# A change to a kernel

A Trainium2 kernel in Tile. Each change is traced through the code before it is run; then its result is given, and at the end why.

## The inputs

From the reference program:

~~~python
kernel_name = 'mk_sandwich_d1_jaxref_r8_e0248d'
_drawn_inputs = setup_inputs
def setup_inputs(seed: int=0):
    np.random.seed(seed)
    _w = jnp.asarray
    def _L0_attn_setup():
        import jax, jax.numpy as jnp
        import numpy as np
        B, T, C = (4, 512, 128)
        key = jax.random.key(seed)
        ks = jax.random.split(key, 6)
        s = 1.0 / np.sqrt(C)
        x = jax.random.normal(ks[0], (B, T, C), dtype=jnp.float32)
        Wi = jax.random.uniform(ks[1], (C, C), jnp.float32, -s, s)
        bi = jax.random.uniform(ks[2], (C,), jnp.float32, -s, s)
        Wr = jax.random.uniform(ks[3], (C, C), jnp.float32, -s, s)
        br = jax.random.uniform(ks[4], (C,), jnp.float32, -s, s)
        cap_lambda = jax.random.uniform(ks[5], (1,), jnp.float32, 0.9, 0.999)
        return {'x': x, 'Wi': Wi, 'bi': bi, 'Wr': Wr, 'br': br, 'cap_lambda': cap_lambda}
    _L0_attn_in = _L0_attn_setup()
    def _L0_ffn_setup():
        import jax, jax.numpy as jnp
        import numpy as np
        E = 32
        K = 4
        H = 128
        I = 96
        ROUTED_SCALING_FACTOR = 1.0
        key = jax.random.key(seed)
        k0, k1, k2, k3, k4, k5 = jax.random.split(key, 6)
        return {'hidden_states': jax.random.normal(k0, (1, 256, H), jnp.float32), 'gate_w': jax.random.normal(k1, (E, H), jnp.float32) * 0.02, 'w1': jax.random.normal(k2, (E, H, I), jnp.float32) * 0.02, 'w3': jax.random.normal(k3, (E, H, I), jnp.float32) * 0.02, 'w2': jax.random.normal(k4, (E, I, H), jnp.float32) * 0.02, 'e_bias': jax.random.normal(k5, (E,), jnp.float32) * 0.02}
    _L0_ffn_in = _L0_ffn_setup()
    _d = {'L0_attn_x': _L0_attn_in['x'], 'L0_attn_Wi': _L0_attn_in['Wi'], 'L0_attn_bi': _L0_attn_in['bi'], 'L0_attn_Wr': _L0_attn_in['Wr'], 'L0_attn_br': _L0_attn_in['br'], 'L0_attn_cap_lambda': _L0_attn_in['cap_lambda'], 'L0_ffn_gate_w': _L0_ffn_in['gate_w'], 'L0_ffn_w1': _L0_ffn_in['w1'], 'L0_ffn_w3': _L0_ffn_in['w3'], 'L0_ffn_w2': _L0_ffn_in['w2'], 'L0_ffn_e_bias': _L0_ffn_in['e_bias']}
    _x0 = _d['L0_attn_x']
    _d['L0_attn_x'] = jax.random.normal(jax.random.fold_in(jax.random.key(seed), 1), (16, 256, 128), dtype=_x0.dtype)
    del _x0
    return _d
def setup_inputs(seed=0):
    import zlib
    import numpy as np
    out = dict(_drawn_inputs(seed))
    spreads = {}
    factors = {'L0_attn_br': 4.451}
    for name, (base, spread) in spreads.items():
        noise = np.random.default_rng([zlib.crc32(name.encode()), seed]).standard_normal(out[name].shape)
        drawn = base * np.exp(spread * noise) if base else spread * noise
        out[name] = jnp.asarray(drawn.astype(out[name].dtype))
    for name, factor in factors.items():
        out[name] = (out[name] * factor).astype(out[name].dtype)
    return out
~~~

## The kernel

This version passes the check below. Lines that stand in the diff are not repeated here, as marked.

~~~python
from contextlib import ExitStack
import concourse.bass as bass
import concourse.tile as tile
from concourse import mybir
from concourse.masks import make_identity
from concourse._compat import with_exitstack
F32 = mybir.dt.float32
BF16 = mybir.dt.bfloat16
I32 = mybir.dt.int32
U32 = mybir.dt.uint32
AF = mybir.ActivationFunctionType
ALU = mybir.AluOpType
AX = mybir.AxisListType
ET = mybir.EngineType
# ... lines 15 to 22 stand in the diff
    tc: tile.TileContext,
    x: bass.AP,
    Wi: bass.AP,
    bi: bass.AP,
    Wr: bass.AP,
    br: bass.AP,
    cap_lambda: bass.AP,
    gate_w: bass.AP,
    w1: bass.AP,
    w3: bass.AP,
    w2: bass.AP,
    e_bias: bass.AP,
    out: bass.AP,
):
    nc = tc.nc
    B, T, C = x.shape
    E, H, I = w1.shape
# ... lines 40 to 63 stand in the diff
    small = ctx.enter_context(tc.tile_pool(name="small", bufs=3))
    blk = ctx.enter_context(tc.tile_pool(name="blk", bufs=3))
    ps_m = ctx.enter_context(tc.tile_pool(name="ps_m", bufs=2, space=bass.MemoryType.PSUM))
    ps_t = ctx.enter_context(tc.tile_pool(name="ps_t", bufs=2, space=bass.MemoryType.PSUM))
    ps_g = ctx.enter_context(tc.tile_pool(name="ps_g", bufs=2, space=bass.MemoryType.PSUM))
    ps_y = ctx.enter_context(tc.tile_pool(name="ps_y", bufs=2, space=bass.MemoryType.PSUM))
# ... lines 70 to 77 stand in the diff
    bi_sb = const.tile([P, 1], F32, name="bi_sb")
    br_sb = const.tile([P, 1], F32, name="br_sb")
    cap = const.tile([P, 1], F32, name="cap")
    eb = const.tile([P, 1, E], F32, name="eb")
    def load_x(c):
        nc.sync.dma_start(
            out=x_all[:, c * TPC : (c + 1) * TPC, :],
            in_=x_rows[:, c * TPC : (c + 1) * TPC, :],
        )
    load_x(0)
    nc.scalar.dma_start(out=wi_in, in_=Wi)
    nc.scalar.dma_start(out=wr_in, in_=Wr)
    nc.scalar.dma_start(out=cap, in_=cap_lambda.partition_broadcast(P))
    nc.scalar.dma_start(out=bi_sb, in_=bi.rearrange("(p o) -> p o", o=1))
# ... lines 92 to 98 stand in the diff
        es = slice(s * E // PIECES, (s + 1) * E // PIECES)
# ... lines 100 to 111 stand in the diff
    nc.gpsimd.affine_select(
        out=before, in_=ones, compare_op=ALU.is_gt, fill=0.0,
        base=0, pattern=[[1, P]], channel_multiplier=-1,
    )
    def iota(name, parts, pattern, base=0, mult=0):
        n = 1
        for _, count in pattern:
            n *= count
        t = const.tile([parts, n], F32, name=name)
        nc.gpsimd.iota(
            t, pattern=pattern, base=base, channel_multiplier=mult,
            allow_small_or_imprecise_dtypes=True,
# ... lines 124 to 140 stand in the diff
    for dst, src, rows in ((wiT, wi_in, P), (wrT, wr_in, P), (gwT, gw_in, E)):
        pt = misc_psum("wT_ps")
        nc.tensor.transpose(pt[:, :rows], src, ident[:rows, :rows])
        nc.scalar.copy(dst, pt[:, :rows])
    decay = const.tile([P, 1], F32, name="decay")
    nabs = const.tile([P, 1], F32, name="nabs")
    nc.vector.tensor_scalar(nabs, cap, -1.0, None, ALU.mult)
    nc.vector.tensor_tensor(nabs, nabs, cap, ALU.min)
    y = const.tile([P, 1], F32, name="y")
    nc.scalar.activation(y, nabs, AF.Exp)
    u = const.tile([P, 1], F32, name="u")
    nc.vector.tensor_scalar(u, y, 1.0, None, ALU.add)
    um1 = const.tile([P, 1], F32, name="um1")
    nc.vector.tensor_scalar(um1, u, 1.0, None, ALU.subtract)
    isz = const.tile([P, 1], F32, name="isz")
    nc.vector.tensor_scalar(isz, um1, 0.0, None, ALU.is_equal)
    lnu = const.tile([P, 1], F32, name="lnu")
    nc.scalar.activation(lnu, u, AF.Ln)
    nc.vector.tensor_tensor(lnu, lnu, isz, ALU.add)
    nc.vector.tensor_tensor(um1, um1, isz, ALU.add)
    nc.vector.reciprocal(um1, um1)
    nc.vector.tensor_tensor(y, y, um1, ALU.mult)
    nc.vector.tensor_tensor(y, y, lnu, ALU.mult)
    nc.vector.tensor_scalar(decay, cap, 0.0, None, ALU.max)
    nc.vector.tensor_tensor(decay, decay, y, ALU.add)
    nc.vector.tensor_scalar(decay, decay, -8.0, None, ALU.mult)
    def layernorm(dst, src, name):
        stats = small.tile([P, TPC, 6], F32, tag="stats", name=f"st_{name}")
        mv = small.tile([P, TPC, 2], F32, tag="mv", name=f"mv_{name}")
        for j in range(TPC):
            nc.vector.bn_stats(stats[:, j, :], src[:, j, :])
        for j in range(TPC):
            nc.vector.bn_aggr(mv[:, j, :], stats[:, j, :])
        rstd = small.tile([P, TPC], F32, tag="rstd", name=f"rs_{name}")
# ... lines 175 to 184 stand in the diff
        pt = misc_psum(f"sw_{name}")
        for j in range(TPC):
# ... lines 187 to 199 stand in the diff
                ins.ins, o.ins.name,
# ... lines 201 to 208 stand in the diff
        xnT = work.tile([P, CH], F32, tag="xnT", name=f"xnT_{c}")
        yield from swap(xnT, xn, f"a{c}")
        gates = []
        for wT, b_sb, n in ((wiT, bi_sb, "i"), (wrT, br_sb, "r")):
            pg = misc_psum(f"p{n}_{c}")
            nc.tensor.matmul(pg, lhsT=wT, rhs=xnT, start=True, stop=True)
            gate = work.tile([P, CH], F32, tag=f"g{n}", name=f"g{n}_{c}")
            nc.scalar.activation(gate, pg, AF.Sigmoid, bias=b_sb)
            gates.append(gate)
        it, rt = gates
        yield
        nc.vector.tensor_tensor(it, it, xnT, ALU.mult)
        at = work.tile([P, CH], F32, tag="at", name=f"at_{c}")
        nc.scalar.activation(at, rt, AF.Exp, scale=decay)
        yield
        root = work.tile([P, CH], F32, tag="root", name=f"root_{c}")
        nc.vector.scalar_tensor_tensor(root, at, -1.0, at, ALU.mult, ALU.mult)
        nc.vector.tensor_scalar(root, root, 1.0, 0.0, ALU.add, ALU.max)
        nc.scalar.activation(root, root, AF.Sqrt)
        yield
        nc.vector.tensor_tensor(root, root, it, ALU.mult)
        hs = work.tile([P, TPC, P], F32, tag="hs", name=f"hs_{c}")
        hs_f = hs.rearrange("d n t -> d (n t)")
        for s in range(SEQS):
            ss = slice(s * T, (s + 1) * T)
            nc.vector.tensor_tensor_scan(
                hs_f[:, ss], at[:, ss], root[:, ss], 0.0, ALU.mult, ALU.add
            )
        yield
        pt = misc_psum(f"back_{c}")
        for j in range(TPC):
            nc.tensor.transpose(pt[:, j * P : (j + 1) * P], hs[:, j, :], ident)
        h1 = work.tile([P, TPC, C], F32, tag="xn", name=f"h1_{c}")
        yield from layernorm(h1, pt.rearrange("p (n c) -> p n c", n=TPC), f"b{c}")
        nc.vector.tensor_tensor(xc, xc, h1, ALU.add)
        yield
        row = work.tile([P, TPC, RW], F32, tag="row", name=f"row_{c}")
        hn = row[:, :, 0:H]
        yield from layernorm(hn, xc, f"c{c}")
        hT = work.tile([P, CH], F32, tag="hT", name=f"hT_{c}")
        yield from swap(hT, hn, f"c{c}")
        pl = misc_psum(f"pl_{c}")
        for j in range(TPC):
            nc.tensor.matmul(
                pl[:, j * E : (j + 1) * E], lhsT=hT[:, j * P : (j + 1) * P], rhs=gwT,
                start=True, stop=True,
            )
# ... lines 256 to 279 stand in the diff
        nc.tensor.matmul(rank[:, 0:TPC, :], lhsT=before, rhs=chose, start=True, stop=False,
                         skip_group_check=True)
        for j in range(TPC - 1):
            nc.tensor.matmul(
                rank[:, j + 1 : TPC, :], lhsT=ones,
                rhs=chose[:, j : j + 1, :].to_broadcast([P, TPC - 1 - j, E]),
                start=False, stop=False, skip_group_check=True,
            )
# ... lines 288 to 347 stand in the diff
        blocks = small.tile([E, 1], F32, tag="blocks", name=f"blocks_{g}")
        nc.vector.tensor_copy(blocks, ni)
        blocks_b = small.tile([E, 1], BF16, tag="blocks_b", name=f"blocks_b_{g}")
        nc.vector.tensor_copy(blocks_b, ni)
        pb = misc_psum(f"first_{g}")
# ... lines 353 to 426 stand in the diff
                pg = ps_g.tile([P, 2, 2 * I], F32, tag="g", name=f"gu_{n_}_{h}")
                for b in range(m):
                    nc.tensor.matmul(
                        pg[:, b, :], lhsT=xT[:, (h + b) * P : (h + b + 1) * P],
                        rhs=w13[:, bass.ds(es[h + b], 1), :].rearrange("h o i -> h (o i)"),
                        start=True, stop=True,
                    )
                nc.scalar.activation(act[:, h : h + m, :], pg[:, :m, 0:I], AF.Silu)
                nc.vector.tensor_tensor(
                    act[:, h : h + m, :], act[:, h : h + m, :], pg[:, :m, I : 2 * I], ALU.mult
                )
            pa = ps_t.tile([P, QB * P], F32, tag="t", name=f"aT_ps_{n_}")
# ... lines 439 to 445 stand in the diff
                    py[:, b, :], lhsT=aT[:, b * P : (b + 1) * P],
                    rhs=w2_sb[:, bass.ds(es[b], 1), :].rearrange("i o h -> i (o h)"),
# ... lines 448 to 506 stand in the diff
]
_OUTS = [((16, 256, 128), "float32")]
def kernel(**inputs):
    import numpy as _np
    import concourse.bacc as _bacc
    import concourse.tile as _tile
    from concourse import mybir as _mybir
    from concourse.bass_utils import run_bass_kernel_spmd as _run
    nc = _bacc.Bacc("TRN2", target_bir_lowering=False, num_devices=1)
    arrays, args = {}, []
    for name in _INS:
        a = _np.ascontiguousarray(inputs[name])
        arrays[f"in_{name}_dram"] = a
        args.append(nc.dram_tensor(f"in_{name}_dram", a.shape, _mybir.dt.from_np(a.dtype), kind="ExternalInput").ap())
    for i, (shape, dtype) in enumerate(_OUTS):
        dt = _mybir.dt.from_np(_np.dtype(dtype))
        args.append(nc.dram_tensor(f"out_{i}_dram", shape, dt, kind="ExternalOutput").ap())
    with _tile.TileContext(nc) as tc:
        tile_gated_scan_then_moe(tc, *args)
    r = _run(nc, [arrays], core_ids=[0])
    got = tuple(r.results[0][f"out_{i}_dram"] for i in range(len(_OUTS)))
    return got[0]
~~~

## The check

Each version is built for the chip and then run in the instruction-level simulator with its race detector on. The run must end, and the outputs must be finite and agree with the reference within bounds. A version can fail by a data race, a semaphore race, a deadlock, NaN or inf, wrong values, a read of memory that it has not written, or a refusal by the build. The simulator fills memory that was never written with NaN and refuses most reads of bytes that still belong to an earlier tile. Tile gives a tile its slot at its first write; tiles of one tag take their slots in the order in which the code first writes them, while other ready work may be reordered; a deadlock over slots is found when the kernel is built. The race detector takes semaphore waits and drains, with what follows from them, as order. Queue order serves between TensorE's matmuls and transposes, except in the row-tile case below; on another engine it does not order a compute instruction's write after an earlier compute instruction's read, whatever the distance. It also counts as data races, when nothing orders them, two engines on one PSUM bank and 32-partition quadrant, reads included; two matmuls from different row tiles of one tiling mode into one bank and quadrant; and two Pool instructions in which different Q7 cores both read or both write the same 16 partitions, the cores being counted from each operand's start partition. A wait on an engine's compute instruction covers its earlier compute instructions. Most reads of SBUF or PSUM bytes last written under another tensor's name are refused, padding included.

## Change 1, to the kernel above

~~~diff
--- before.py
+++ after.py
@@ -15,8 +15,7 @@
 P = 128
 EPS = 1e-5
 K = 4
-NGROUP = 2
-NOWHERE = 1.0e6
+GROUPS = (2, 4, 2)
 @with_exitstack
 def tile_gated_scan_then_moe(
     ctx: ExitStack,
@@ -40,24 +39,25 @@
     N = B * T
     TPC = 4
     CH = TPC * P
-    TG = N // NGROUP
-    NC = TG // CH
-    NT = TG // P
     SEQS = CH // T
-    NB = TG * K // P + E - 1
-    ST = TG + P
-    RW = H + K + 1
+    NG = len(GROUPS)
+    FIRST = [sum(GROUPS[:g]) for g in range(NG)]
+    TG = [CH * n for n in GROUPS]
+    ST = [t + P for t in TG]
+    NB = [t * K // P + E - 1 for t in TG]
+    NBM = max(NB)
+    RW = H + E
     QB = 4
-    assert C == P and H == P and CH % T == 0
+    assert C == P and H == P and CH % T == 0 and sum(GROUPS) * CH == N
     x_rows = x.rearrange("b t c -> (b t) c").rearrange("(n p) c -> p n c", p=P)
     out_rows = out.rearrange("b t c -> (b t) c").rearrange("(n p) c -> p n c", p=P)
     rows_in = [
-        nc.dram_tensor(f"rows_in_{g}", (E * ST + P, RW), F32, kind="Internal").ap()
-        for g in range(NGROUP)
+        nc.dram_tensor(f"rows_in_{g}", (E * ST[g], RW), F32, kind="Internal").ap()
+        for g in range(NG)
     ]
     rows_out = [
-        nc.dram_tensor(f"rows_out_{g}", (K * TG, H), F32, kind="Internal").ap()
-        for g in range(NGROUP)
+        nc.dram_tensor(f"rows_out_{g}", (NB[g] * P, H), F32, kind="Internal").ap()
+        for g in range(NG)
     ]
     const = ctx.enter_context(tc.tile_pool(name="const", bufs=1))
     work = ctx.enter_context(tc.tile_pool(name="work", bufs=2))
@@ -70,8 +70,8 @@
     def misc_psum(name, dtype=F32):
         return ps_m.tile([P, CH], dtype, tag="misc", name=name)
     x_all = const.tile([P, N // P, C], F32, name="x_all")
-    w13 = const.tile([P, E + 1, 2 * I], F32, name="w13")
-    w2_sb = const.tile([I, E + 1, H], F32, name="w2_sb")
+    w13 = const.tile([P, E, 2 * I], F32, name="w13")
+    w2_sb = const.tile([I, E, H], F32, name="w2_sb")
     wi_in = const.tile([P, C], F32, name="wi_in")
     wr_in = const.tile([P, C], F32, name="wr_in")
     gw_in = const.tile([E, H], F32, name="gw_in")
@@ -92,7 +92,9 @@
     nc.scalar.dma_start(out=br_sb, in_=br.rearrange("(p o) -> p o", o=1))
     nc.scalar.dma_start(out=gw_in, in_=gate_w)
     nc.scalar.dma_start(out=eb[:, 0, :], in_=e_bias.partition_broadcast(P))
-    for c in range(1, N // CH):
+    for c in range(1, GROUPS[0]):
+        load_x(c)
+    for c in range(GROUPS[0], FIRST[1] + GROUPS[1]):
         load_x(c)
     PIECES = 4
     for s in range(PIECES):
@@ -100,12 +102,12 @@
         nc.sync.dma_start(out=w13[:, es, 0:I], in_=w1[es].rearrange("e h i -> h e i"))
         nc.sync.dma_start(out=w13[:, es, I : 2 * I], in_=w3[es].rearrange("e h i -> h e i"))
         nc.sync.dma_start(out=w2_sb[:, es, :], in_=w2[es].rearrange("e i h -> i e h"))
+    for c in range(FIRST[2], N // CH):
+        load_x(c)
     ident = const.tile([P, P], F32, name="ident")
     make_identity(nc, ident)
     eps_t = const.tile([P, 1], F32, name="eps_t")
     nc.gpsimd.memset(eps_t, EPS)
-    nc.gpsimd.memset(w13[:, E, :], 0.0)
-    nc.gpsimd.memset(w2_sb[:, E, :], 0.0)
     ones = const.tile([P, P], BF16, name="ones")
     nc.gpsimd.memset(ones, 1.0)
     before = const.tile([P, P], BF16, name="before")
@@ -124,17 +126,19 @@
         )
         return t
     expert_of = iota("expert_of", P, [[1, E]])
-    room_of = iota("room_of", P, [[ST, E]])
-    kth = iota("kth", P, [[TG, K]])
-    token_of = iota("token_of", P, [[P, NT]], mult=1)
-    part_of = iota("part_of", P, [[0, 1]], mult=1)
-    block_of = iota("block_of", E, [[1, NB]])
-    slot_of = iota("slot_of", P, [[P, NB]], mult=1)
-    first_of = iota("first_of", E, [[P, NB]])
-    own_room = iota("own_room", E, [[0, 1]], mult=ST)
-    unused = iota("unused", P, [[0, 1]], base=E * ST, mult=1)
+    room_of = [iota(f"room_of_{g}", P, [[ST[g], E]]) for g in range(NG)]
+    block_of = iota("block_of", E, [[1, NBM]])
+    own_e = iota("own_e", E, [[0, 1]], mult=1)
+    own_room = [iota(f"own_room_{g}", E, [[0, 1]], mult=ST[g]) for g in range(NG)]
+    ones_f = const.tile([E, P], F32, name="ones_f")
+    nc.gpsimd.memset(ones_f, 1.0)
     zeros = const.tile([P, RW], F32, name="zeros")
     nc.gpsimd.memset(zeros, 0.0)
+    NONE = -3.3e38
+    picks = [const.tile([P, TPC, 8], F32, name=f"picks_{i}") for i in range(2)]
+    sels = [const.tile([P, TPC, E + K], F32, name=f"sels_{i}") for i in range(2)]
+    for t in (*picks, *sels):
+        nc.gpsimd.memset(t, NONE)
     wiT = const.tile([P, C], F32, name="wiT")
     wrT = const.tile([P, C], F32, name="wrT")
     gwT = const.tile([P, E], F32, name="gwT")
@@ -175,10 +179,12 @@
         nc.scalar.activation(rstd, mv[:, :, 1], AF.Sqrt, bias=eps_t)
         yield
         nc.vector.reciprocal(rstd, rstd)
-        for j in range(TPC):
-            nc.vector.tensor_scalar(
-                dst[:, j, :], src[:, j, :], mv[:, j, 0:1], rstd[:, j : j + 1],
-                ALU.subtract, ALU.mult,
+        shift = small.tile([P, TPC], F32, tag="shift", name=f"sh_{name}")
+        nc.vector.scalar_tensor_tensor(shift, mv[:, :, 0], -1.0, rstd, ALU.mult, ALU.mult)
+        for j in range(TPC):
+            nc.scalar.activation(
+                dst[:, j, :], src[:, j, :], AF.Identity,
+                bias=shift[:, j : j + 1], scale=rstd[:, j : j + 1],
             )
         yield
     def swap(dst, src, name):
@@ -187,13 +193,16 @@
             nc.tensor.transpose(pt[:, j * P : (j + 1) * P], src[:, j, :], ident)
         nc.scalar.copy(dst, pt)
         yield
-    filled = [const.tile([P, E], F32, name=f"filled_{g}") for g in range(NGROUP)]
-    share = [const.tile([P, NT, K], F32, name=f"share_{g}") for g in range(NGROUP)]
-    sent = [[] for _ in range(NGROUP)]
-    back = [[] for _ in range(NGROUP)]
-    for g in range(NGROUP):
-        nc.gpsimd.tensor_copy(filled[g], room_of)
-        sent[g].append(nc.sync.dma_start(out=rows_in[g][E * ST :, :], in_=zeros))
+    filled = [const.tile([P, E], F32, name=f"filled_{g}") for g in range(NG)]
+    picked = [const.tile([P, TG[g] // P, E], BF16, name=f"picked_{g}") for g in range(NG)]
+    places = [const.tile([P, TG[g] // P, E], F32, name=f"places_{g}") for g in range(NG)]
+    sent = [[] for _ in range(NG)]
+    done = [[] for _ in range(NG)]
+    for g in range(NG):
+        nc.gpsimd.tensor_copy(filled[g], room_of[g])
+    def apart(ins, key):
+        tc.declare_no_dep(ins.ins, group=key, reason="rows of their own")
+        tc.add_to_no_dep_group(key, ins.ins)
     def after(ins, others):
         for o in others:
             tc.add_manual_dep(
@@ -201,8 +210,13 @@
                 mybir.DependencyInfo(mybir.DependencyClass.Sync, mybir.DependencyReason.DATA),
                 reason="rows in DRAM",
             )
+    def highest(rows, spot, name):
+        top = small.tile([P, TPC, 8], F32, tag="top", name=f"hi_{name}")
+        for j in range(TPC):
+            nc.vector.max(top[:, j, :], spot[:, j, :])
+        nc.vector.tensor_scalar(rows, top[:, :, 0:K], 1.0, None, ALU.subtract)
     def mix(g, cg):
-        c = g * NC + cg
+        c = FIRST[g] + cg
         xc = x_all[:, c * TPC : (c + 1) * TPC, :]
         xn = work.tile([P, TPC, C], F32, tag="xn", name=f"xn_{c}")
         yield from layernorm(xn, xc, f"a{c}")
@@ -256,24 +270,20 @@
         scores = small.tile([P, TPC, E], F32, tag="scores", name=f"sc_{c}")
         nc.scalar.activation(scores.rearrange("p n e -> p (n e)"), pl[:, : TPC * E], AF.Sigmoid)
         yield
-        sel = small.tile([P, TPC, E], F32, tag="sel", name=f"sel_{c}")
-        nc.vector.tensor_tensor(sel, scores, eb.to_broadcast([P, TPC, E]), ALU.add)
+        sel, pick = sels[c % 2], picks[c % 2]
+        nc.vector.tensor_tensor(sel[:, :, 0:E], scores, eb.to_broadcast([P, TPC, E]), ALU.add)
         top = small.tile([P, TPC, 8], F32, tag="top", name=f"top_{c}")
-        which = small.tile([P, TPC, 8], U32, tag="which", name=f"which_{c}")
-        for j in range(TPC):
-            nc.vector.max(top[:, j, :], sel[:, j, :])
-        for j in range(TPC):
-            nc.vector.max_index(which[:, j, :], top[:, j, :], sel[:, j, :])
-        hot = work.tile([P, TPC, K, E], F32, tag="hot", name=f"hot_{c}")
-        nc.vector.tensor_tensor(
-            hot,
-            expert_of.unsqueeze(1).unsqueeze(1).to_broadcast([P, TPC, K, E]),
-            which[:, :, 0:K].unsqueeze(3).to_broadcast([P, TPC, K, E]),
-            ALU.is_equal,
-        )
-        chose = small.tile([P, TPC, E], BF16, tag="chose", name=f"chose_{c}")
-        with nc.allow_low_precision("counts of at most one"):
-            nc.vector.tensor_reduce(chose, hot.rearrange("p j k e -> p j e k"), AX.X, ALU.add)
+        for j in range(TPC):
+            nc.vector.max(top[:, j, :], sel[:, j, 0:E])
+        nc.vector.tensor_copy(pick[:, :, 0:K], top[:, :, 0:K])
+        rest = small.tile([P, TPC, E + K], F32, tag="rest", name=f"rest_{c}")
+        for j in range(TPC):
+            nc.vector.match_replace(
+                rest[:, j, :], in_to_replace=pick[:, j, :], in_values=sel[:, j, :],
+                imm_value=3.3e38,
+            )
+        chose = picked[g][:, cg * TPC : (cg + 1) * TPC, :]
+        nc.vector.tensor_tensor(chose, rest[:, :, 0:E], sel[:, :, 0:E], ALU.not_equal)
         yield
         pr = misc_psum(f"rank_{c}")
         rank = pr[:, : (TPC + 1) * E].rearrange("p (j e) -> p j e", e=E)
@@ -288,60 +298,54 @@
         for j in range(TPC):
             nc.tensor.matmul(rank[:, TPC, :], lhsT=ones, rhs=chose[:, j, :],
                              start=False, stop=(j == TPC - 1), skip_group_check=True)
-        place = small.tile([P, TPC, E], F32, tag="place", name=f"place_{c}")
+        comb = small.tile([P, TPC, E], F32, tag="comb", name=f"comb_{c}")
+        nc.vector.tensor_tensor(comb, chose, scores, ALU.mult)
+        total = small.tile([P, TPC, 1], F32, tag="total", name=f"tot_{c}")
+        nc.vector.tensor_reduce(total[:, :, 0], comb, AX.X, ALU.add)
+        nc.vector.reciprocal(total, total)
+        nc.vector.tensor_tensor(
+            row[:, :, H:RW], comb, total.to_broadcast([P, TPC, E]), ALU.mult
+        )
+        place = places[g][:, cg * TPC : (cg + 1) * TPC, :]
         nc.vector.tensor_tensor(
             place, rank[:, 0:TPC, :], filled[g].unsqueeze(1).to_broadcast([P, TPC, E]), ALU.add
         )
         nc.vector.tensor_tensor(filled[g], filled[g], rank[:, TPC, :], ALU.add)
-        yield
-        prod = work.tile([P, TPC, K, E], F32, tag="prod", name=f"prod_{c}")
-        nc.vector.tensor_tensor(
-            prod, hot, place.unsqueeze(2).to_broadcast([P, TPC, K, E]), ALU.mult
-        )
-        nc.vector.tensor_reduce(row[:, :, H : H + K], prod, AX.X, ALU.add)
-        nc.vector.tensor_copy(
-            row[:, :, H + K : RW], token_of[:, cg * TPC : (cg + 1) * TPC].unsqueeze(2)
+        spot = small.tile([P, TPC, E], F32, tag="spot", name=f"spot_{c}")
+        nc.vector.scalar_tensor_tensor(
+            spot.rearrange("p n e -> p (n e)"), place.rearrange("p n e -> p (n e)"), 1.0,
+            chose.rearrange("p n e -> p (n e)"), ALU.add, ALU.mult,
         )
         rows = small.tile([P, TPC, K], I32, tag="rows", name=f"rows_{c}")
-        nc.vector.tensor_copy(rows, row[:, :, H : H + K])
+        highest(rows, spot, c)
         for j in range(TPC):
             for k in range(K):
-                sent[g].append(
-                    nc.gpsimd.indirect_dma_start(
-                        out=rows_in[g],
-                        out_offset=bass.IndirectOffsetOnAxis(ap=rows[:, j, k : k + 1], axis=0),
-                        in_=row[:, j, :], in_offset=None,
-                        bounds_check=E * ST - 1, oob_is_err=False,
-                    )
+                ins = nc.gpsimd.indirect_dma_start(
+                    out=rows_in[g],
+                    out_offset=bass.IndirectOffsetOnAxis(ap=rows[:, j, k : k + 1], axis=0),
+                    in_=row[:, j, :], in_offset=None,
+                    bounds_check=E * ST[g] - 1, oob_is_err=False,
                 )
-        yield
-        wk = small.tile([P, TPC, K], F32, tag="wk", name=f"wk_{c}")
-        nc.vector.tensor_tensor(
-            prod, hot, scores.unsqueeze(2).to_broadcast([P, TPC, K, E]), ALU.mult
-        )
-        nc.vector.tensor_reduce(wk, prod, AX.X, ALU.add)
-        total = small.tile([P, TPC, 1], F32, tag="total", name=f"tot_{c}")
-        nc.vector.tensor_reduce(total[:, :, 0], wk, AX.X, ALU.add)
-        nc.vector.reciprocal(total, total)
-        nc.vector.tensor_tensor(
-            share[g][:, cg * TPC : (cg + 1) * TPC, :], wk, total.to_broadcast([P, TPC, K]),
-            ALU.mult,
-        )
+                apart(ins, f"in_{g}")
+                sent[g].append(ins)
         yield
     def table(g):
+        nb = NB[g]
         ends = const.tile([1, E], I32, name=f"ends_{g}")
         nc.vector.tensor_copy(ends, filled[g][0:1, :])
         for e in range(0, E, 4):
             _, rs = nc.values_load_multi_w_load_instructions(
-                ends[0:1, e : e + 4], engines={ET.SP}, min_val=0, max_val=E * ST - P,
+                ends[0:1, e : e + 4], engines={ET.SP}, min_val=0, max_val=E * ST[g] - P,
                 skip_runtime_bounds_check_because="an expert has at most ST - 128 rows",
             )
             for r in rs:
-                sent[g].append(nc.sync.dma_start(out=rows_in[g][bass.ds(r, P), :], in_=zeros))
+                ins = nc.sync.dma_start(out=rows_in[g][bass.ds(r, P), :], in_=zeros)
+                apart(ins, f"in_{g}")
+                sent[g].append(ins)
         pt = misc_psum(f"cnt_{g}")
         nc.tensor.transpose(pt[:E, :P], filled[g], ident)
         n = small.tile([E, 1], F32, tag="n", name=f"n_{g}")
-        nc.vector.tensor_tensor(n, pt[:E, 0:1], own_room, ALU.subtract)
+        nc.vector.tensor_tensor(n, pt[:E, 0:1], own_room[g], ALU.subtract)
         ni = small.tile([E, 1], I32, tag="ni", name=f"ni_{g}")
         nc.vector.tensor_scalar(ni, n, float(P - 1), None, ALU.add)
         nc.vector.tensor_scalar(ni, ni, 7, None, ALU.arith_shift_right)
@@ -353,74 +357,69 @@
         nc.tensor.matmul(pb[:E, 0:1], lhsT=before[:E, :E], rhs=blocks_b, start=True, stop=True)
         first = small.tile([E, 1], F32, tag="first", name=f"first_{g}")
         nc.vector.tensor_copy(first, pb[:E, 0:1])
-        last = small.tile([E, 1], F32, tag="last", name=f"last_{g}")
-        nc.vector.tensor_tensor(last, first, blocks, ALU.add)
-        past = small.tile([E, 1], F32, tag="past", name=f"past_{g}")
-        nc.vector.scalar_tensor_tensor(past, first, float(P), n, ALU.mult, ALU.add)
-        parts = small.tile([E, 3, NB], BF16, tag="parts", name=f"parts_{g}", bufs=1)
-        nc.vector.tensor_scalar(parts[:, 0, :], block_of, last, None, ALU.is_ge)
-        nc.vector.tensor_scalar(parts[:, 1, :], block_of, last, blocks, ALU.is_ge, ALU.mult)
-        live = small.tile([E, NB], F32, tag="live", name=f"live_{g}", bufs=1)
-        nc.vector.tensor_scalar(live, first_of, past, -1.0, ALU.subtract, ALU.mult)
-        nc.vector.tensor_scalar(live, live, float(P), 0.0, ALU.min, ALU.max)
+        end = small.tile([E, 1], F32, tag="end", name=f"end_{g}")
+        nc.vector.tensor_tensor(end, first, blocks, ALU.add)
+        move = small.tile([E, 1], F32, tag="move", name=f"move_{g}")
         nc.vector.scalar_tensor_tensor(
-            parts[:, 2, :], block_of, first, live, ALU.is_ge, ALU.mult
-        )
+            move, first, float(P), own_room[g], ALU.mult, ALU.subtract
+        )
+        spread = small.tile([E, E], F32, tag="spread", name=f"spread_{g}")
+        nc.vector.tensor_scalar(spread, ident[:E, :E], move, None, ALU.mult)
+        pm = misc_psum(f"move_{g}")
+        nc.tensor.matmul(pm[:, :E], lhsT=ones_f, rhs=spread, start=True, stop=True)
+        moved = const.tile([P, E], F32, name=f"moved_{g}")
+        nc.vector.tensor_scalar(moved, pm[:, :E], 1.0, None, ALU.add)
+        live = small.tile([E, nb], F32, tag="live", name=f"live_{g}", bufs=1)
+        nc.vector.tensor_scalar(live, block_of[:, :nb], end, None, ALU.is_lt)
+        nc.vector.scalar_tensor_tensor(
+            live, block_of[:, :nb], first, live, ALU.is_ge, ALU.mult
+        )
+        parts = small.tile([E, 2, nb], F32, tag="parts", name=f"parts_{g}", bufs=1)
+        nc.vector.tensor_scalar(
+            parts[:, 0, :], block_of[:, :nb], float(P), move, ALU.mult, ALU.subtract
+        )
+        nc.vector.tensor_tensor(parts[:, 0, :], parts[:, 0, :], live, ALU.mult)
+        nc.vector.tensor_scalar(parts[:, 1, :], live, own_e, None, ALU.mult)
         ps = misc_psum(f"list_{g}")
         nc.tensor.matmul(
-            ps[:, : 3 * NB], lhsT=ones[:E, :], rhs=parts.rearrange("e s i -> e (s i)"),
+            ps[0:1, : 2 * nb], lhsT=ones_f[:, 0:1], rhs=parts.rearrange("e s i -> e (s i)"),
             start=True, stop=True,
         )
-        whose, skip, used = (ps[:, s * NB : (s + 1) * NB] for s in range(3))
-        own = const.tile([P, NB], F32, name=f"own_{g}")
-        nc.vector.scalar_tensor_tensor(own, whose, float(ST), slot_of, ALU.mult, ALU.add)
-        nc.vector.scalar_tensor_tensor(own, skip, -float(P), own, ALU.mult, ALU.add)
-        nc.vector.tensor_scalar(own, own, unused, None, ALU.min)
-        real = const.tile([P, NB], I32, name=f"real_{g}")
-        nc.vector.tensor_scalar(real, used, part_of, None, ALU.is_gt)
-        where = const.tile([P, NB], I32, name=f"where_{g}")
-        nc.vector.tensor_copy(where[0:1, :], own[0:1, :])
-        expert = const.tile([P, NB], I32, name=f"expert_{g}")
-        nc.vector.tensor_copy(expert[0:1, :], whose[0:1, :])
-        return own, real, where, expert
-    def experts(g, own, real, where, expert):
-        for q in range(0, NB, QB):
-            nb = min(QB, NB - q)
+        lists = const.tile([1, 2, nb], I32, name=f"lists_{g}")
+        nc.vector.tensor_copy(lists.rearrange("o s i -> o (s i)"), ps[0:1, : 2 * nb])
+        return lists, moved
+    def experts(g, lists):
+        nb_all = NB[g]
+        for q in range(0, nb_all, QB):
+            nb = min(QB, nb_all - q)
             n_ = f"{g}_{q}"
-            xb = blk.tile([P, QB, RW], F32, tag="xb", name=f"xb_{n_}", bufs=4)
+            xb = blk.tile([P, QB, H], F32, tag="xb", name=f"xb_{n_}", bufs=4)
+            wb = blk.tile([P, QB], F32, tag="wb", name=f"wb_{n_}", bufs=4)
             _, rs = nc.values_load_multi_w_load_instructions(
-                where[0:1, q : q + nb], engines={ET.SP}, min_val=0, max_val=E * ST,
-                skip_runtime_bounds_check_because="a block starts within the table",
+                lists[0:1, 0, q : q + nb], engines={ET.SP}, min_val=0, max_val=E * ST[g] - P,
+                skip_runtime_bounds_check_because="a block lies within its expert's rows",
+            )
+            _, ws = nc.values_load_multi_w_load_instructions(
+                lists[0:1, 1, q : q + nb], engines={ET.SP}, min_val=0, max_val=E - 1,
+                skip_runtime_bounds_check_because="an expert's number",
             )
             for b, r in enumerate(rs):
-                ld = nc.sync.dma_start(out=xb[:, b, :], in_=rows_in[g][bass.ds(r, P), :])
+                ld = nc.sync.dma_start(out=xb[:, b, :], in_=rows_in[g][bass.ds(r, P), 0:H])
                 after(ld, sent[g])
-            hit = small.tile([P, QB, K], F32, tag="hit", name=f"hit_{n_}")
-            nc.vector.tensor_tensor(
-                hit[:, :nb, :], xb[:, :nb, H : H + K],
-                own[:, q : q + nb].unsqueeze(2).to_broadcast([P, nb, K]), ALU.is_equal,
-            )
-            nc.vector.tensor_tensor(
-                hit[:, :nb, :], hit[:, :nb, :],
-                kth.unsqueeze(1).to_broadcast([P, nb, K]), ALU.mult,
-            )
-            dest = small.tile([P, QB], F32, tag="dest", name=f"dest_{n_}")
-            nc.vector.tensor_reduce(dest[:, :nb], hit[:, :nb, :], AX.X, ALU.add)
-            nc.vector.tensor_tensor(dest[:, :nb], dest[:, :nb], xb[:, :nb, RW - 1], ALU.add)
-            goal = small.tile([P, QB], F32, tag="goal", name=f"goal_{n_}")
-            nc.gpsimd.memset(goal, NOWHERE)
-            nc.vector.copy_predicated(goal[:, :nb], real[:, q : q + nb], dest[:, :nb])
-            goal_i = small.tile([P, QB], I32, tag="goal_i", name=f"goal_i_{n_}", bufs=4)
-            nc.vector.tensor_copy(goal_i[:, :nb], goal[:, :nb])
+                ld = nc.sync.dma_start(
+                    out=wb[:, b : b + 1],
+                    in_=rows_in[g][:, H:RW][bass.ds(r, P), bass.ds(ws[b], 1)],
+                )
+                after(ld, sent[g])
             pt = ps_t.tile([P, QB * P], F32, tag="t", name=f"xT_ps_{n_}")
             for b in range(nb):
-                nc.tensor.transpose(pt[:, b * P : (b + 1) * P], xb[:, b, 0:H], ident)
+                nc.tensor.transpose(pt[:, b * P : (b + 1) * P], xb[:, b, :], ident)
             xT = blk.tile([P, QB * P], F32, tag="xT", name=f"xT_{n_}")
             nc.scalar.copy(xT[:, : nb * P], pt[:, : nb * P])
             act = blk.tile([P, QB, I], F32, tag="act", name=f"act_{n_}")
             _, es = nc.values_load_multi_w_load_instructions(
-                expert[0:1, q : q + nb], engines={ET.PE}, min_val=0, max_val=E,
-                skip_runtime_bounds_check_because="an expert's number, or E",
+                lists[0:1, 1, q : q + nb], engines={ET.PE}, min_val=0, max_val=E - 1,
+                skip_runtime_bounds_check_because="an expert's number",
             )
             for h in range(0, nb, 2):
                 m = min(2, nb - h)
@@ -439,7 +438,7 @@
             for b in range(nb):
                 nc.tensor.transpose(pa[:I, b * P : (b + 1) * P], act[:, b, :], ident)
             aT = blk.tile([I, QB * P], F32, tag="aT", name=f"aT_{n_}")
-            nc.scalar.copy(aT[:, : nb * P], pa[:I, : nb * P])
+            nc.vector.tensor_copy(aT[:, : nb * P], pa[:I, : nb * P])
             py = ps_y.tile([P, QB, H], F32, tag="y", name=f"y_ps_{n_}")
             for b in range(nb):
                 nc.tensor.matmul(
@@ -448,59 +447,73 @@
                     start=True, stop=True,
                 )
             yb = blk.tile([P, QB, H], F32, tag="yb", name=f"yb_{n_}", bufs=4)
-            nc.vector.tensor_copy(yb[:, :nb, :], py[:, :nb, :])
             for b in range(nb):
-                back[g].append(
-                    nc.gpsimd.indirect_dma_start(
-                        out=rows_out[g],
-                        out_offset=bass.IndirectOffsetOnAxis(ap=goal_i[:, b : b + 1], axis=0),
-                        in_=yb[:, b, :], in_offset=None,
-                        bounds_check=K * TG - 1, oob_is_err=False,
-                    )
+                nc.scalar.mul(yb[:, b, :], py[:, b, :], wb[:, b : b + 1])
+            ins = nc.sync.dma_start(
+                out=rows_out[g].rearrange("(i p) h -> p i h", p=P)[:, q : q + nb, :],
+                in_=yb[:, :nb, :],
+            )
+            done[g].append(ins)
+            yield
+    def combine(g, moved, cg):
+        c = FIRST[g] + cg
+        xc = x_all[:, c * TPC : (c + 1) * TPC, :]
+        span = slice(cg * TPC, (cg + 1) * TPC)
+        spot = small.tile([P, TPC, E], F32, tag="spot", name=f"from_{c}")
+        nc.vector.tensor_tensor(
+            spot, places[g][:, span, :], moved.unsqueeze(1).to_broadcast([P, TPC, E]), ALU.add
+        )
+        nc.vector.tensor_tensor(spot, spot, picked[g][:, span, :], ALU.mult)
+        rows = small.tile([P, TPC, K], I32, tag="rows", name=f"slots_{c}")
+        highest(rows, spot, f"d{c}")
+        yk = work.tile([P, TPC, K, H], F32, tag="yk", name=f"yk_{c}")
+        for j in range(TPC):
+            for k in range(K):
+                ins = nc.gpsimd.indirect_dma_start(
+                    out=yk[:, j, k, :], out_offset=None, in_=rows_out[g],
+                    in_offset=bass.IndirectOffsetOnAxis(ap=rows[:, j, k : k + 1], axis=0),
+                    bounds_check=NB[g] * P - 1, oob_is_err=False,
                 )
-            yield
-    def combine(g, cg):
-        c = g * NC + cg
-        xc = x_all[:, c * TPC : (c + 1) * TPC, :]
-        yk = work.tile([P, TPC, K, H], F32, tag="yk", name=f"yk_{c}")
-        view = rows_out[g].rearrange("(k n p) h -> p k n h", k=K, p=P)
-        for k in range(K):
-            eng = nc.sync if k % 2 else nc.scalar
-            ld = eng.dma_start(out=yk[:, :, k, :], in_=view[:, k, cg * TPC : (cg + 1) * TPC, :])
-            after(ld, back[g])
-        yield
+                after(ins, done[g])
+        yield
+        nc.vector.tensor_tensor(yk[:, :, 0:2, :], yk[:, :, 0:2, :], yk[:, :, 2:4, :], ALU.add)
         ff = work.tile([P, TPC, H], F32, tag="ff", name=f"ff_{c}")
-        for j in range(TPC):
-            w = share[g][:, cg * TPC + j, :]
-            nc.vector.tensor_scalar(ff[:, j, :], yk[:, j, 0, :], w[:, 0:1], None, ALU.mult)
-            for k in range(1, K):
-                nc.vector.scalar_tensor_tensor(
-                    ff[:, j, :], yk[:, j, k, :], w[:, k : k + 1], ff[:, j, :],
-                    ALU.mult, ALU.add,
-                )
+        nc.vector.tensor_tensor(ff, yk[:, :, 0, :], yk[:, :, 1, :], ALU.add)
         yield
         res = work.tile([P, TPC, C], F32, tag="res", name=f"res_{c}")
         yield from layernorm(res, ff, f"d{c}")
-        nc.gpsimd.tensor_tensor(res, res, xc, ALU.add)
+        nc.vector.tensor_tensor(res, res, xc, ALU.add)
         nc.sync.dma_start(out=out_rows[:, c * TPC : (c + 1) * TPC, :], in_=res)
         yield
     def in_turn(*generators):
         for g in generators:
             yield from g
+    def side_by_side(*generators):
+        todo = list(generators)
+        while todo:
+            for g in list(todo):
+                if next(g, todo) is todo:
+                    todo.remove(g)
+            yield
     def run(main, beside=iter(()), each=1):
         for _ in main:
             for _ in range(each):
                 next(beside, None)
         for _ in beside:
             pass
-    run(in_turn(*(mix(0, cg) for cg in range(NC))))
-    for g in range(NGROUP):
-        blocks = table(g)
-        todo = [combine(g - 1, cg) for cg in range(NC)] if g else []
-        if g + 1 < NGROUP:
-            todo += [mix(g + 1, cg) for cg in range(NC)]
-        run(experts(g, *blocks), in_turn(*todo), each=3)
-    run(in_turn(*(combine(NGROUP - 1, cg) for cg in range(NC))))
+    def mixes(g):
+        return in_turn(*(
+            side_by_side(*(mix(g, cg) for cg in range(first, min(first + 2, GROUPS[g]))))
+            for first in range(0, GROUPS[g], 2)
+        ))
+    run(mixes(0))
+    moved = {}
+    for g in range(NG):
+        lists, moved[g] = table(g)
+        todo = [mixes(g + 1)] if g + 1 < NG else []
+        todo += [combine(g - 1, moved[g - 1], cg) for cg in range(GROUPS[g - 1])] if g else []
+        run(experts(g, lists), in_turn(*todo), each=2)
+    run(in_turn(*(combine(NG - 1, moved[NG - 1], cg) for cg in range(GROUPS[-1]))))
 _INS = [
     "L0_attn_x", "L0_attn_Wi", "L0_attn_bi", "L0_attn_Wr", "L0_attn_br", "L0_attn_cap_lambda",
     "L0_ffn_gate_w", "L0_ffn_w1", "L0_ffn_w3", "L0_ffn_w2", "L0_ffn_e_bias",
~~~

### Trace

1. Hunks in order.
   - Constants: `GROUPS = (2, 4, 2)`; `FIRST`, `TG`, `ST`, `NB` become lists, and `RW = H + E`.
   - DRAM tables `rows_in`, `rows_out` are resized; `w13` and `w2_sb` lose slot E.
   - The x loads are reordered around the weights.
   - New constants: `room_of`, `own_room`, `own_e`, `ones_f`, `picks`, `sels`.
   - `layernorm` normalises on ScalarE with a `shift` tile.
   - `picked`, `places`, `apart` and `highest` are new.
   - `mix` selects by `match_replace` and writes all E weights into `row`.
   - `table` returns `lists` and `moved`; `experts` loads `wb` and stores slots densely.
   - `combine` gathers; `side_by_side` interleaves two mixes.

2. Numbers. N = 4096 and CH = 512 give 8 chunks; sum(GROUPS) = 8 satisfies the assert. FIRST = [0, 2, 6], TG = [1024, 2048, 1024], ST = [1152, 2176, 1152], NB = [63, 95, 63], RW = 160. x loads: 0; range(1, 2); range(2, 6); range(6, 8). All eight chunks are written.

3. Is the routing mask right? `sel` has 36 columns: 32 scores, and four of NONE from the memset. `pick` holds the top four values and four NONEs. `match_replace` consumes the four NONEs on columns 32 to 35 and the four top values on four scores, so `rest` differs from `sel` at exactly four of the first 32. Every byte of `pick` and `sel` is written under its own name by the memset and the two DVE writes. Chunks c and c+1 of a pair take opposite parities, since every pair starts at an even c (0, 2, 4, 6). The four replaced scores are the mask.

4. Are `rows` right? `place` is at least 0, so (place+1)*chose is at least 1 for four experts and 0 elsewhere. `max` returns eight in descending order; the first four less 1 are the four rows. The largest is below 32*2176 = 69632, exact in fp32. Sorting loses the k order, but nothing uses k any more: the weight travels in column H+e and the final sum is symmetric.

5. Does an expert block read unwritten DRAM? Rows own_room..own_room+n-1 come from scatters, and `table` writes 128 zero rows at `ends`. Block k of an expert covers up to 128*ceil(n/128)-1, at most n+126, inside n+127. A block outside every expert has live = 0, so it gets start 0 and expert 0. Rows 0..127 of expert 0 are scattered or zero for any n, including n = 0. The removed tail of P rows is no longer addressed. The greatest zero start is 31*ST+TG = E*ST-P, equal to `max_val`. That closes the read.

6. `apart` removes the tracked order among writers of one table. Do any two touch the same bytes? Scatter rows are distinct, since `rank` counts earlier choices and `filled` carries the chunks. The zero rows start where an expert's last scattered row ends, and end at most at the next room. Readers are outside the group and take `after(ld, sent[g])` on all writers; `sent[0]` holds 32 scatters and 32 zero writes by then, because `run(mixes(0))` and `table(0)` are traced first. So the bytes are disjoint. Whether the detector resolves an indirect write to its rows is not printed, and some doubt stays there.

7. Table arithmetic. `move` = 128*first - own_room. `spread` is its diagonal, and `ones_f` (32 by 128, fp32) copies it to every partition; `moved` adds 1. A slot is place + move = 128*first + rank. `parts[:, 0, :]` is 128*i - move = own_room + 128*(i-first), masked by first <= i < end. One expert is live per block, so the fp32 column sum has one nonzero term. Width 2*95 = 190 of 512 columns, one bank. The block count is at most 4t/128 + 31 = NB. `parts` and `live` with bufs=1 are released by the list matmul before the next table, so slots do not interlock.

8. Weights. `bass.ds(ws[b], 1)` selects column H+e of the block's rows, 128 runs of one element. `wb` columns below nb are written, and only those are read by `nc.scalar.mul`. A [P, 1] scale is legal on ScalarE: the Trainium skill allows ACTIVATE a per-partition scale, and PSUM as input. Zero rows have weight 0 and finite `py`. `comb` is divided by its sum over four positive sigmoids, so there is no division by zero.

9. Dense output and gather. The store puts block q+b, partition p at row (q+b)*128+p, which matches 128*first + rank. `after(ins, done[g])` covers every store: combine of group g is first advanced in `run(experts(g + 1, ...))`, after all of `experts(g)` was traced. For g = 2 it follows the last `run`. All 16 slices of `yk` are gathered; the two adds sum k = 0..3. The in-place add has identical patterns for output and first input.

10. Deadlock from `side_by_side`? Both mixes have equal yields, so they go in lockstep. The long-lived PSUM tile is `back_{c}`, read across the yields of `layernorm`: two tiles, two slots of "misc". The next "misc" tile, the swap of step c, is first written only after the same mix's `back` was last read. `pg` tiles are consumed at once, and `rank` in one step. In `work`, "xn" holds xn_A, xn_B, then h1_A after the swap of xn_A; two slots suffice. In `small`, `mv`, `rstd` and `scores` have two live of three. Combine follows the mixes through `in_turn`. "top" and "spot" are used within one step. No circular wait appears.

11. Layernorm: `shift` = -mean*rstd, then Identity(rstd*x + shift), equal to the old expression. For "b", ScalarE reads the PSUM bank that `bn_stats` read, but `rstd` depends on those statistics, so the reads are ordered. `aT` now comes from PSUM through VectorE, which the Trainium skill permits.

12. Space: gone are `hot`, `prod`, `own`, `real`; new are `places` (4 KiB) and `picked` (2 KiB), while `yk` keeps its size. Growth is small. Register numbers on SP double to eight per quad; the allocator is not shown. Expert indices stay at or below 31, so the missing slot E is never read.

13. Weighing: no fault was found. The riskiest new access is the unordered set of writes into `rows_in`. It is closed by distinct rows and by `after(ld, sent[g])` ahead of both loads. Remaining doubt lies in how the detector treats those indirect writes, and in builder rules for the two-register load. The forecast is a pass.

Verdict before the run: it passes the check (chance of passing: 76 in 100).

### Result

The version passed the check. It also gave the right result on a Trainium2 chip.

## Why change 1 passed

A near version failed with a data race:

~~~text
RaceCondition: Single-core race (core 0)
WRITE(rows_out_0) without proper synchronization with prior op WRITE(rows_out_0) that updates DMAHW4_49 to 128, but this WRITE only waited on DMAHW4_49 >= 112. Both are SDMA packets (numbered per (queue, engine) ring, over the whole run, in the order their producers registered them): prior is packets on HWDGE queue of SP (qSPDynamicHW) engines 0,1,2,3,4,5,6,7,8,9,10,11,12,13,14,15 (#53 on engine 0); current is packets on HWDGE queue of SP (qSPDynamicHW) engines 0,1,2,3,4,5,6,7,8,9,10,11,12,13,14,15 (#54 on engine 0): the two DMAs spray these bytes over their engines differently (or the simulat [cut]
[cut]
~~~

From that version to this one (the hunks that bear on the fault; 14 others are left out):

~~~diff
--- before.py
+++ after.py
@@ -52,9 +53,9 @@
     out_rows = out.rearrange("b t c -> (b t) c").rearrange("(n p) c -> p n c", p=P)
     rows_in = [
-        nc.dram_tensor(f"rows_in_{g}", (E * TG[g], RW), F32, kind="Internal").ap()
+        nc.dram_tensor(f"rows_in_{g}", (E * ST[g], RW), F32, kind="Internal").ap()
         for g in range(NG)
     ]
     rows_out = [
-        nc.dram_tensor(f"rows_out_{g}", (E * TG[g], H), F32, kind="Internal").ap()
+        nc.dram_tensor(f"rows_out_{g}", (NB[g] * P, H), F32, kind="Internal").ap()
         for g in range(NG)
     ]
@@ -349,6 +360,14 @@
         end = small.tile([E, 1], F32, tag="end", name=f"end_{g}")
         nc.vector.tensor_tensor(end, first, blocks, ALU.add)
-        last = small.tile([E, 1], F32, tag="last", name=f"last_{g}")
-        nc.vector.tensor_scalar(last, n, -float(P), 0.0, ALU.add, ALU.max)
+        move = small.tile([E, 1], F32, tag="move", name=f"move_{g}")
+        nc.vector.scalar_tensor_tensor(
+            move, first, float(P), own_room[g], ALU.mult, ALU.subtract
+        )
+        spread = small.tile([E, E], F32, tag="spread", name=f"spread_{g}")
+        nc.vector.tensor_scalar(spread, ident[:E, :E], move, None, ALU.mult)
+        pm = misc_psum(f"move_{g}")
+        nc.tensor.matmul(pm[:, :E], lhsT=ones_f, rhs=spread, start=True, stop=True)
+        moved = const.tile([P, E], F32, name=f"moved_{g}")
+        nc.vector.tensor_scalar(moved, pm[:, :E], 1.0, None, ALU.add)
         live = small.tile([E, nb], F32, tag="live", name=f"live_{g}", bufs=1)
         nc.vector.tensor_scalar(live, block_of[:, :nb], end, None, ALU.is_lt)
@@ -358,8 +377,5 @@
         parts = small.tile([E, 2, nb], F32, tag="parts", name=f"parts_{g}", bufs=1)
         nc.vector.tensor_scalar(
-            parts[:, 0, :], block_of[:, :nb], first, float(P), ALU.subtract, ALU.mult
-        )
-        nc.vector.tensor_scalar(
-            parts[:, 0, :], parts[:, 0, :], last, own_room[g], ALU.min, ALU.add
+            parts[:, 0, :], block_of[:, :nb], float(P), move, ALU.mult, ALU.subtract
         )
         nc.vector.tensor_tensor(parts[:, 0, :], parts[:, 0, :], live, ALU.mult)
@@ -434,11 +450,21 @@
             for b in range(nb):
                 nc.scalar.mul(yb[:, b, :], py[:, b, :], wb[:, b : b + 1])
-                ins = nc.sync.dma_start(out=rows_out[g][bass.ds(rs[b], P), :], in_=yb[:, b, :])
-                apart(ins, f"out_{g}")
-                done[g].append(ins)
+            ins = nc.sync.dma_start(
+                out=rows_out[g].rearrange("(i p) h -> p i h", p=P)[:, q : q + nb, :],
+                in_=yb[:, :nb, :],
+            )
+            done[g].append(ins)
             yield
-    def combine(g, cg):
+    def combine(g, moved, cg):
         c = FIRST[g] + cg
         xc = x_all[:, c * TPC : (c + 1) * TPC, :]
+        span = slice(cg * TPC, (cg + 1) * TPC)
+        spot = small.tile([P, TPC, E], F32, tag="spot", name=f"from_{c}")
+        nc.vector.tensor_tensor(
+            spot, places[g][:, span, :], moved.unsqueeze(1).to_broadcast([P, TPC, E]), ALU.add
+        )
+        nc.vector.tensor_tensor(spot, spot, picked[g][:, span, :], ALU.mult)
+        rows = small.tile([P, TPC, K], I32, tag="rows", name=f"slots_{c}")
+        highest(rows, spot, f"d{c}")
         yk = work.tile([P, TPC, K, H], F32, tag="yk", name=f"yk_{c}")
         for j in range(TPC):
@@ -446,8 +472,6 @@
                 ins = nc.gpsimd.indirect_dma_start(
                     out=yk[:, j, k, :], out_offset=None, in_=rows_out[g],
-                    in_offset=bass.IndirectOffsetOnAxis(
-                        ap=places[g][:, cg * TPC + j, k : k + 1], axis=0
-                    ),
-                    bounds_check=E * TG[g] - 1, oob_is_err=False,
+                    in_offset=bass.IndirectOffsetOnAxis(ap=rows[:, j, k : k + 1], axis=0),
+                    bounds_check=NB[g] * P - 1, oob_is_err=False,
                 )
                 after(ins, done[g])
~~~

Many blocks are stored to `rows_out`, and no two may write the same row without order. The line that keeps this right is the dense store, `rows_out[g].rearrange("(i p) h -> p i h", p=P)[:, q : q + nb, :]`: block i owns rows 128*i to 128*i+127, idle blocks included, inside `NB[g] * P` rows. `combine` finds them through `moved`, since place + `move` = 128*first + rank.

The near version stored to `rows_out[g][bass.ds(rs[b], P), :]`, the row the block was loaded from. It pulled an expert's last block back with `ALU.min` against `last`: for n = 200 the starts are 0 and 72, so rows 72 to 127 are written twice. Each idle block had start 0, so two of them overlap fully. `apart(ins, f"out_{g}")` had declared those writes independent; the version that passed also drops that call on the stores to `rows_out`, so they are no longer exempt from Tile's tracking. The message fits this: WRITE against WRITE on `rows_out_0`, both on SP's queue, waiting for 112 where 128 was due, one DMA short. Which two blocks met is not named; idle or pulled-back ones are likely.

The deciding rule is in the Trainium skill, on the page "DMA: Bandwidth & Descriptors": two DMAs through one queue are not ordered, and order comes only from waiting for the full completion count of the first.

The trace in hindsight. Step 9 decided it: it derives "row (q+b)*128+p", which gives every block rows of its own. It stops at matching the gather and never says that two stores cannot overlap. Step 13 names `rows_in` as the riskiest access, while the near version broke on `rows_out`. Step 1 is wrong in listing `room_of` and `own_room` as new, since both existed and became one tile per group. The pass settles for the simulator the doubts of steps 6 and 12: the indirect writes into `rows_in` drew no race report, and the eight SP registers per quad built. Those doubts rested on detector and allocator behaviour that is not printed.

To carry over. When writes to a DRAM table are declared independent, compute each write's row range, with idle and clamped blocks included, and check that no two meet. A shared DMA queue does not order them.
